# A change to a kernel

A Trainium2 kernel in raw Bass. Each change is traced through the code before it is run; then its result is given, and at the end why.

## The inputs

From the reference program:

~~~python
kernel_name = 'mk_metaformer_d1_conv_nchw256_r2_66d7ad'
_drawn_inputs = setup_inputs
def setup_inputs(seed: int=0):
    np.random.seed(seed)
    _w = jnp.asarray
    def _rec_inputs():
        import jax
        import jax.numpy as jnp
        _gk = jax.random.key(seed)
        x = -0.000125 + 0.9999 * jax.random.normal(jax.random.fold_in(_gk, 1), (32, 128, 32, 32), jnp.float32)
        return x
    x = _rec_inputs()
    def _L0_conv_setup():
        import jax, jax.numpy as jnp
        from jax import lax
        import numpy as np
        K = 3
        PAD = 1
        STRIDE = 1
        key = jax.random.key(seed)
        ks = jax.random.split(key, 6)
        b, c, h, w = (32, 128, 32, 32)
        dim = 128
        x = jax.random.normal(ks[0], (b, c, h, w), dtype=jnp.float32)
        w1 = jax.random.normal(ks[1], (dim * K * K, dim), dtype=jnp.float32) * 0.02
        b1 = jax.random.normal(ks[2], (dim * K * K,), dtype=jnp.float32) * 0.02
        w2 = jax.random.normal(ks[3], (dim * K * K, dim), dtype=jnp.float32) * 0.02
        b2 = jax.random.normal(ks[4], (dim * K * K,), dtype=jnp.float32) * 0.02
        bias = jnp.zeros((dim,), dtype=jnp.float32)
        return {'x': x, 'w1': w1, 'b1': b1, 'w2': w2, 'b2': b2, 'bias': bias}
    _L0_conv_all = _L0_conv_setup()
    _L0_conv_in = {k: v for k, v in _L0_conv_all.items() if k in ('w1', 'b1', 'w2', 'b2', 'bias')}
    del _L0_conv_all
    def _L0_ffn_setup():
        import jax, jax.numpy as jnp
        import numpy as np
        TOP_K = 2
        key = jax.random.key(seed)
        ks = jax.random.split(key, 4)
        B, L, D, H, E = (8, 2048, 128, 512, 8)
        s = 0.02
        return {'x': jax.random.normal(ks[0], (B, L, D), jnp.float32), 'Wg': jax.random.normal(ks[1], (D, E), jnp.float32) * s, 'bg': jnp.zeros((E,), jnp.float32), 'W1': jax.random.normal(ks[2], (E, D, H), jnp.float32) * s, 'b1': jnp.zeros((E, H), jnp.float32), 'W2': jax.random.normal(ks[3], (E, H, D), jnp.float32) * s, 'b2': jnp.zeros((E, D), jnp.float32)}
    _L0_ffn_all = _L0_ffn_setup()
    _L0_ffn_in = {k: v for k, v in _L0_ffn_all.items() if k in ('Wg', 'bg', 'W1', 'b1', 'W2', 'b2')}
    del _L0_ffn_all
    return {'x': x, 'L0_conv_w1': _L0_conv_in['w1'], 'L0_conv_b1': _L0_conv_in['b1'], 'L0_conv_w2': _L0_conv_in['w2'], 'L0_conv_b2': _L0_conv_in['b2'], 'L0_conv_bias': _L0_conv_in['bias'], 'L0_ffn_Wg': _L0_ffn_in['Wg'], 'L0_ffn_bg': _L0_ffn_in['bg'], 'L0_ffn_W1': _L0_ffn_in['W1'], 'L0_ffn_b1': _L0_ffn_in['b1'], 'L0_ffn_W2': _L0_ffn_in['W2'], 'L0_ffn_b2': _L0_ffn_in['b2']}
def setup_inputs(seed=0):
    import zlib
    import numpy as np
    out = dict(_drawn_inputs(seed))
    spreads = {'L0_conv_bias': (0.0, 0.33),
     'L0_ffn_bg': (0.0, 0.741),
     'L0_ffn_b1': (0.0, 0.8),
     'L0_ffn_b2': (0.0, 0.467)}
    factors = {'L0_ffn_Wg': 3.31, 'L0_ffn_W1': 6.1, 'L0_ffn_W2': 5.562}
    for name, (base, spread) in spreads.items():
        noise = np.random.default_rng([zlib.crc32(name.encode()), seed]).standard_normal(out[name].shape)
        drawn = base * np.exp(spread * noise) if base else spread * noise
        out[name] = jnp.asarray(drawn.astype(out[name].dtype))
    for name, factor in factors.items():
        out[name] = (out[name] * factor).astype(out[name].dtype)
    return out
~~~

## The kernel

This version passes the check below. Parts that the changes do not touch are left out, as marked.

~~~python
from contextlib import ExitStack
import concourse.bass as bass
from concourse import mybir
ALU = mybir.AluOpType
ACT = mybir.ActivationFunctionType
AX_X = mybir.AxisListType.X
F32 = mybir.dt.float32
F16 = mybir.dt.float16
BF16 = mybir.dt.bfloat16
I32 = mybir.dt.int32
U32 = mybir.dt.uint32
P = 128
TAPS = 9
# ... lines 14 to 19 left out
class Chain:
    def __init__(self, eng, sem, per_round):
        self.eng, self.sem, self.per_round, self.base, self.n = eng, sem, per_round, 0, 0
    def begin(self, n):
        self.base, self.n = n * self.per_round, 0
    def begin_at(self, base):
        self.base, self.n = base, 0
    def mark(self, ins):
        self.n += 1
        ins.then_inc(self.sem, 1)
    def wait(self):
        self.eng.wait_ge(self.sem, self.base + self.n)
    def link(self, ins):
        self.mark(ins)
        self.wait()
    def end(self):
        assert self.n == self.per_round, (self.n, self.per_round)
def conv_moe_block(nc, x, conv_w1, conv_b1, conv_w2, conv_b2, conv_bias, Wg, bg, W1, b1, W2, b2, out):
    NIMG, C, HH, WW = x.shape
    PIX = HH * WW
    NBLK = PIX // P
    NTOK = NIMG * PIX
    E, D, H = W1.shape
# ... lines 43 to 45 left out
    assert C == P and D == P and NBLK * P == PIX
    NU, NB2 = NIMG // 2, 2 * NBLK
    assert NIMG % 8 == 0
    CENTER = TAPS // 2
    PE_TAPS = (CENTER, 1, 3, 5)
    N_PE = len(PE_TAPS)
    MORE = 7
    G = E + 1
# ... lines 54 to 59 stand in the diff
    UP_A = 2
    NUP = UP_A * (2 * E - UP_A - 1) // 2
    NREG = max(NUP, NPAIR - NUP)
    T = 2 * P
    TB = T // P
    CAP = NTOK + 2 * T
    OFF = [a * (2 * E - a - 1) // 2 for a in range(E - 1)]
    NT = (NTOK + NPAIR * (T - 1)) // T
    NT_COLS = -(-NT // P)
    KS = 32
    QF = (NIMG // 2) * KS
# ... lines 71 to 75 left out
    assert 4 * NBLK == KS and KS >= NPAIR and PIX == 4 * QTR
    RW = D + 5
    W_LO, W_HI, ID, NMR, RSTD = range(D, D + 5)
    O_1H, O_1L, O_2, O_B2 = 0, H, 2 * H, 4 * H
    EW = 4 * H + D
    RING = 12
# ... lines 82 to 87 stand in the diff
    x_v = x.rearrange("n c h w -> n c (h w)")
    out_v = out.rearrange("n c h w -> n c (h w)")
    row = lambda v, n: v.rearrange("(a n) -> a n", a=1)
    with ExitStack() as ctx:
        def sb(name, shape, dt=F32, held=ctx):
            return held.enter_context(nc.sbuf_tensor(name, shape, dt))
        def psum(name, cols):
            return ctx.enter_context(nc.psum_tensor(name, [P, cols], F32))
        def sem(name):
            return ctx.enter_context(nc.semaphore(name))
# ... lines 98 to 100 left out
        ident = sb("ident", [P, P])
# ... lines 102 to 111 left out
        stage = sb("stage", [P, E * H])
# ... lines 113 to 130 left out
        psA = psum("psA", 1024)
# ... lines 132 to 138 left out
        s_load = sem("weights_loaded")
        s_stage = sem("stage_loaded")
        s_const = sem("constants_made")
        s_ones, s_centre = sem("ones_made"), sem("centre_w_made")
        s_high2 = sem("w2_high")
        s_b2, s_b1 = sem("b2_loaded"), sem("b1_negated")
        s_high, s_low = sem("weights_high"), sem("weights_low")
        s_shift = sem("w1_centred")
        s_setup_pe = sem("setup_products")
        s_setup_act, s_setup_low = sem("setup_act"), sem("setup_low")
        pool16_ready = sem("pool16_ready")
        s_setup_dve = sem("setup_dve")
        x_in = [sem(f"x_in{j}") for j in range(4)]
        xc_ready, sq_ready, var_ready, ln_ready, sd_ready = map(sem, ("xc_ready", "sq_ready", "var_ready", "ln_ready", "sd_ready"))
        l_ready, sum_ready = sem("l_ready"), sem("sum_ready")
        tap_ready, z_ready, ez_ready, taps_ready, diag_ready, conv_ready = map(
            sem, ("tap_ready", "z_ready", "ez_ready", "taps_ready", "diag_ready", "conv_ready"))
        cv_ready, x_used, x1_ready = map(sem, ("cv_ready", "x_used", "x1_ready"))
        tok_ready, stat_ready, ssq_ready, tln_ready, rstd_ready, kept = map(
            sem, ("tok_ready", "stat_ready", "ssq_ready", "tln_ready", "rstd_ready", "kept"))
        lg_ready, gap_ready, e2_ready, pairs_ready, rank_ready, idx_ready = map(
            sem, ("lg_ready", "gap_ready", "e2_ready", "pairs_ready", "rank_ready", "idx_ready"))
        rank_read, routed_ready = sem("rank_read"), sem("routed_ready")
        rows_out = [sem(f"rows_out{j}") for j in range(5)]
        ch_tap, ch_win, ch4, chb = map(sem, ("dve_tap_logits", "dve_window", "dve_s4", "dve_b"))
        tab_ready, tab_turned, tab_in, padded, need_ready = map(sem, ("tab_ready", "tab_turned", "tab_in", "padded", "need_ready"))
        row_in = [sem(f"row_in{r}") for r in range(RING)]
        y_out = [sem(f"y_out{r}") for r in range(RING)]
        xn_done, row_seen = sem("xn_done"), sem("row_seen")
        xT_ready, xh_done, xl_done, h_ready, g_done, hi_dve, hi_act, lo_done, y_ready, ya_done, yt_done = map(
            sem, ("xT_ready", "xh_done", "xl_done", "h_ready", "g_done", "hi_dve", "hi_act", "lo_done", "y_ready",
                  "ya_done", "yt_done"))
        ye_in = [sem(f"ye_in{j}") for j in range(4)]
        yT_ready, o_ready = sem("yT_ready"), sem("o_ready")
        o_out = [sem(f"o_out{j}") for j in range(4)]
        yq_in = [sem(f"yq_in{c}") for c in range(4)]
        oq_out = [sem(f"oq_out{c}") for c in range(4)]
        oq_done = sem("oq_done")
# ... lines 177 to 179 left out
        taps = [sb(f"taps{p}", [P, TAPS, 2]) for p in range(2)]
# ... lines 181 to 189 left out
        pos = sb("pos", [P, NB2, NPAIR])
        hist = sb("hist", [P, (NU + 1) * NPAIR])
        idx = [sb(f"idx{p}", [P, NB2], I32) for p in range(3)]
        zero28 = sb("zero28", [P, NPAIR])
        cw_flat = cw[:, :, :].rearrange("p a k -> p (a k)")
        up_to, new, tend, jump = (cw_flat[:, a:a + n] for a, n in ((0, QF + KS), (QF + KS, QF), (2 * QF + KS, QF), (3 * QF + KS, QF)))
        base_i = sb("base_i", [P, NPAIR], I32)
        tp, tst, trow, ta, tb_, tt1, down_, tq, over = (sb(n, [P, NT_COLS]) for n in ("tp", "tst", "trow", "ta", "tb", "tt1", "grows_down", "queue_at", "over"))
        tq_i = sb("tq_i", [P, NT_COLS], I32)
        past = sb("past", [P, NT_COLS, E - 2])
        off_k, off_step = sb("off_k", [P, E - 2]), sb("off_step", [P, E - 2])
        tab = sb("tab", [1, NT_COLS * P], I32)
        need = sb("need", [1, 2], I32)
        tab_off = sb("tab_off", [1, NT_COLS * P * 2], I32)
        phase_a = ExitStack()
        xb = [sb(f"xb{j}", [P, PIX], held=phase_a) for j in range(4)]
        sq = sb("sq", [P, PIX], held=phase_a)
        lnv = sb("lnv", [P, PIX], held=phase_a)
        sd = sb("sd", [P, PIX], held=phase_a)
        seen, spare = lnv[:, 0:NU * NPAIR], lnv[:, QF:QF + NU * NPAIR].bitcast(I32)
# ... lines 210 to 222 stand in the diff
        xh = [sb(f"xh{q}", [P, T], F16) for q in range(4)]
        xl = [sb(f"xl{q}", [P, T], F16) for q in range(4)]
        g = [sb(f"g{side}", [P, HS * T]) for side in range(2)]
        gh = [[sb(f"gh{side}{q}", [P, HS * T], F16) for q in range(2)] for side in range(2)]
        gl = [[sb(f"gl{side}{q}", [P, HS * T], F16) for q in range(2)] for side in range(2)]
        ya = [sb(f"ya{q}", [P, TB, 2 * D]) for q in range(4)]
        yt = [sb(f"yt{r}", [P, TB, D]) for r in range(RING)]
        yq = [sb(f"yq{c}", [P, 2, D]) for c in range(4)]
# ... lines 231 to 239 left out
        class Step:
# ... lines 241 to 245 left out
            def count(self, stage, per, more):
                return per * 2 * self.t + (per * (self.r - (stage - 1)) + more)
            def turns(self, stage):
                return self.t + (self.r - (stage - 1)) // 2
            def next(self):
                return Step(self.t + self.r, 1 - self.r)
            def slot(self, stage):
                return (self.r - (stage - 1)) % 2
            def last(self, stage):
# ... lines 255 to 260 stand in the diff
                step(Step(s // 2, s % 2))
            with eng.Fori(FIRST // 2, LAST // 2, 1) as t:
                for r in range(2):
                    step(Step(t, r))
            for s in range(LAST, NU):
# ... lines 266 to 275 left out
        def pad(eng, k):
# ... lines 277 to 283 left out
            eng.dma_start(rows_dram[bass.ds(first, T), :].rearrange("(p b) f -> p b f", b=TB), pad_rows[:, :, :]).then_inc(padded, 16)
        block = ctx.enter_context(nc.Block())
        @block.sync
        def _(sp):
            for free in oq_out:
                sp.sem_inc(free, 16)
            sp.sem_inc(oq_done, 2)
            def load(n, q):
                sp.dma_start(xb[q][:, :], x_v[n] if isinstance(n, int) else x_v[bass.ds(n, 1)].rearrange("a c m -> (a c) m")).then_inc(x_in[q], 16)
# ... lines 293 to 301 left out
            ):
                sp.dma_start(dst, src).then_inc(s_load, 16)
            for j in range(1, 4):
                load(j, j)
            sp.dma_start(stage_2, W2.rearrange("e (s p) d -> p e s d", p=P)).then_inc(s_stage, 16)
            sp.wait_ge(s_const, 1)
            b2_flat = b2.rearrange("(a e) d -> a (e d)", a=1)
            sp.dma_start(b2st[0:1, :], b2_flat).then_inc(s_b2, 16)
            sp.dma_start(b2st[32:33, :], b2_flat).then_inc(s_b2, 16)
            sp.wait_ge(s_low, 1)
            sp.dma_start(stage_1, W1.rearrange("e d h -> d e h")).then_inc(s_stage, 16)
            with sp.Fori(0, NIMG // 4 - 1, 1) as t:
                for j in range(4):
                    sp.wait_ge(x_used, 4 * t + j + 1)
                    load(4 * t + j + 4, j)
            sp.wait_ge(tab_ready, 1)
            for k in range(NPAIR // 2 + 1):
                pad(sp, k)
            sp.wait_ge(tab_in, 1)
            for j, turns in enumerate((NU // 2, NU // 2, NU // 2 - 1, NU // 2 - 1)):
                sp.wait_ge(rows_out[j], 16 * NBLK * turns)
            sp.wait_ge(need_ready, 1)
            need_rows = sp.value_load(need[0:1, 0:1], min_val=16, max_val=16 * NB2)
            need_pads = sp.value_load(need[0:1, 1:2], min_val=16, max_val=16 * (NPAIR + 1))
            def load_rows(first, r):
                sp.dma_start(rt[r][:, :, :], rows_dram[bass.ds(first, T), :].rearrange("(p b) f -> p b f", b=TB)).then_inc(row_in[r], 16)
            def load_quarter(c, n):
                sp.dma_start(yq[c][:, :, :], y_img[bass.ds(n, 1), :, 2 * c:2 * c + 2, :].rearrange("a p b d -> (a p) b d")).then_inc(yq_in[c], 16)
            def store_quarter(c, n):
                sp.dma_start(out_v[bass.ds(n, 1), :, c * QTR:(c + 1) * QTR].rearrange("a c m -> (a c) m"), oq[c][:, :]).then_inc(oq_out[c], 16)
            def load_image(n):
                j = n % 4
                sp.dma_start(ye[j][:, :, :], y_img[n]).then_inc(ye_in[j], 16)
            def turnover(j, r, t):
                if not isinstance(j, int) or j < NT:
                    first = sp.value_load(tab[0:1, j:j + 1] if isinstance(j, int) else tab[0:1, bass.ds(j, 1)], min_val=0, max_val=NREG * CAP)
                sp.wait_ge(y_out[r], 16 * TB * t)
# ... lines 339 to 342 left out
                if not isinstance(j, int) or 0 <= j - lag < NQ:
                    sp.wait_ge(oq_done, j - lag + 3)
                    store_quarter(c, n)
                c, n = (r - Q_SP) % 4, 3 * t + (r - Q_SP) // 4
                if not isinstance(j, int) or 0 <= j - Q_SP < NQ:
                    if not isinstance(j, int) or j - Q_SP >= 4:
                        sp.wait_ge(xT_ready, j - Q_SP + Q_PE)
                    load_quarter(c, n)
            for r in range(RING):
                first = sp.value_load(tab[0:1, r:r + 1], min_val=0, max_val=NREG * CAP)
# ... lines 353 to 361 stand in the diff
                    sp.wait_ge(y_out[r], 16 * TB * t)
                    load_rows(first, r)
            for j in range(Q_SP, Q_SP + RING):
                turnover(j, j % RING, j // RING)
            with sp.Fori(Q_SP // RING + 1, ROUNDS, 1) as t:
# ... lines 367 to 375 left out
            for j in range(4):
                sp.wait_ge(o_out[j], 16)
                sp.wait_ge(oq_out[j], 16 + 16 * (NQ // 4))
        @block.gpsimd
        def _(pool):
            gp = nc.gpsimd
            gp.memset(ones[:, :], 1.0)
            gp.memset(mean_w[:, :], 1.0 / C)
            gp.memset(eps_c[:, :], LN_C_EPS).then_inc(s_ones, 1)
            pool.wait_ge(s_ones, 1)
            gp.affine_select(out=ident[:, :], in_=ones[:, :], compare_op=ALU.is_equal, fill=0.0, base=0,
                             pattern=[[-1, P]], channel_multiplier=1).then_inc(s_ones, 1)
            gp.memset(b2st[:, :], 0.0).then_inc(s_const, 1)
            for j in range(4):
                gp.memset(lp[j][:, :, :], 0.0)
            gp.memset(ones_b[:, :], 1.0)
# ... lines 392 to 397 stand in the diff
            for p, pair in enumerate((0, 1, NU - 1)):
                gp.iota(rows[p][:, :, ID].rearrange("p (k b) -> p k b", k=2).bitcast(I32), [[PIX, 2], [1, NBLK]], base=(2 * pair - 4) * PIX,
                        channel_multiplier=NBLK)
            gp.memset(pad_rows[:, :, :], 0.0)
            gp.iota(desc[:, :], [[-1, E]], base=E, channel_multiplier=0, allow_small_or_imprecise_dtypes=True)
            gp.iota(tile_no[:, :], [[P, NT_COLS]], base=0, channel_multiplier=1, allow_small_or_imprecise_dtypes=True)
            gp.iota(pair_base[:, :], [[1, NPAIR]], base=0, channel_multiplier=0,
                    allow_small_or_imprecise_dtypes=True).then_inc(s_const, 1)
            pool.wait_ge(s_const, 2)
            gp.iota(pad_rows[:, :, ID].bitcast(I32), [[0, TB]], base=NTOK, channel_multiplier=1)
            gp.affine_select(out=tri[:, :], in_=ones[:, :], compare_op=ALU.is_gt, fill=0.0, base=0,
                             pattern=[[1, P]], channel_multiplier=-1).then_inc(s_const, 1)
# ... lines 410 to 414 left out
            def scatter(p):
# ... lines 416 to 420 left out
                for b in range(NB2):
                    gp.indirect_dma_start(rows_dram, bass.IndirectOffsetOnAxis(ap=idx[p][:, b:b + 1].bitcast(U32), axis=0),
                                          rows[p][:, b, :], None).then_inc(rows_out[2 * p + b // NBLK if p < 2 else 4], 16)
# ... lines 424 to 428 left out
            def normalise(j, r, t):
                q = r % 4
                pool.wait_ge(row_in[r % RING], 16 * (t + r // RING + 1))
                if not isinstance(j, int) or j >= 4:
                    pool.wait_ge(xT_ready, j - 3)
                pool.sem_inc(row_seen, 1)
                for b in range(TB):
                    last = gp.tensor_scalar(xn[q][:, b, :], rt[r % RING][:, b, 0:D], rt[r % RING][:, b, RSTD:RSTD + 1],
                                            rt[r % RING][:, b, NMR:NMR + 1], ALU.mult, ALU.add)
                last.then_inc(xn_done, 1)
            def finish(j, r):
                pool.wait_ge(ya_done, 2 * j + 2)
                gp.tensor_tensor(yt[r][:, :, :], ya[r % 4][:, :, 0:D], ya[r % 4][:, :, D:2 * D], ALU.add).then_inc(yt_done, 1)
                pool.reg_alu(tiles, tiles, 1, ALU.add)
                pool.wait_ge(s_const, 3)
                pool.wait_ge(yt_done, tiles)
# ... lines 445 to 451 stand in the diff
                finish(j, j)
            with pool.Fori(1, ROUNDS - 1, 1) as t:
                for r in range(RING):
                    normalise(RING * t + r + AHEAD, r + AHEAD, t)
                    finish(RING * t + r, r)
            for j in range(RING * (ROUNDS - 1), NT):
                if j + AHEAD < NT:
                    normalise(j + AHEAD, (j + AHEAD) % RING, (j + AHEAD) // RING)
                finish(j, j % RING)
        @block.scalar
        def _(act):
            sc_ = nc.scalar
            act.wait_ge(s_ones, 1)
            sc_.add_instruction(mybir.InstLoadActFuncSet(name=nc.get_next_instruction_name(), act_func_set_id=EXP_LN_TABLES, ins=[], outs=[]))
            def high_taps(n):
                act.wait_ge(s_setup_pe, n + 1)
                sc_.activation(cwT[:, n // 3, 3 * (n % 3):3 * (n % 3) + 3, 0, :], psT[:, (n % 2) * HALF:(n % 2) * HALF + 3 * P].rearrange("p (k c) -> p k c", c=P),
                               ACT.Copy, scale=(2 * (n // 3) - 1) * WSCALE).then_inc(s_setup_act, 1)
            def gate_bias():
                act.wait_ge(s_setup_pe, 7)
                sc_.activation(bgb[:, :], psG[:, 64:64 + E], ACT.Copy).then_inc(s_setup_act, 1)
            def high_w2(first, end):
                if first == 0:
                    act.wait_ge(s_stage, 16)
                for e in range(first, end):
                    sc_.activation(w2_e[:, e, :, 0, :], stage_2[:, e, :, :], ACT.Copy, scale=WSCALE).then_inc(s_high2, 1)
            def high_b2():
                act.wait_ge(s_b2, 32)
                sc_.activation(b2_e, b2st[:, :].rearrange("p (e d) -> p e d", e=E), ACT.Copy, scale=WSCALE).then_inc(s_high, 2)
            def square(st_, k):
# ... lines 482 to 484 left out
                sc_.activation(sq[:, :], psA[:, :], ACT.Square).then_inc(sq_ready, 1)
            def inv_std(st_, k, h):
# ... lines 487 to 489 left out
                sc_.activation(lnv[:, cols], psVar, ACT.Ln, bias=eps_c[:, :]).then_inc(ln_ready, 1)
# ... lines 491 to 493 left out
                sc_.activation(sd[:, cols], lnv[:, cols], ACT.Exp, scale=-0.5).then_inc(sd_ready, 1)
            def sum_up(st_, k):
                act.wait_ge(l_ready, st_.count(1, 2, k + 1))
                sc_.activation(img(sq), inner(2 * st_.slot(1) + k), ACT.Copy, scale=1.0 / PIX, accum_out=pooled[st_.slot(1)][:, 0, k:k + 1]).then_inc(sum_ready, 1)
            def diagonals(st_, k):
# ... lines 499 to 505 stand in the diff
                last.then_inc(diag_ready, 1)
            def take(st_, k, h):
                act.wait_ge(conv_ready, st_.count(2, 4, 2 * k + h + 1))
                if not st_.fixed or 2 * st_.t + st_.r > 1:
                    act.wait_ge(x_used, st_.count(2, 2, k - 1))
                sc_.activation(cv[k][:, h * HALF:(h + 1) * HALF], psConv, ACT.Identity, bias=conv_b[:, :], scale=1.0).then_inc(cv_ready, 1)
            def token_std(st_, k):
# ... lines 513 to 526 left out
                sc_.activation(tln[:, :], ssq[:, :], ACT.Ln, bias=eps_t[:, :], scale=1.0 / D).then_inc(tln_ready, 1)
                act.wait_ge(tln_ready, n)
                sc_.activation(rstd[st_.slot(3)][:, k * NBLK:(k + 1) * NBLK], tln[:, :], ACT.Exp, scale=-0.5).then_inc(rstd_ready, 1)
            def keep(st_, k):
                p = st_.row_slot(3)
                if not st_.fixed or (st_.turns(3) > 0 and not st_.last(3)):
                    act.wait_ge(rows_out[2 * p + k], 16 * NBLK * st_.turns(3))
# ... lines 534 to 538 left out
                sc_.activation(rows[p][:, blks, RSTD], rstd[st_.slot(3)][:, blks], ACT.Copy, scale=2.0).then_inc(kept, 1)
            def weights_of(st_):
                act.wait_ge(gap_ready, st_.count(4, 1, 1))
                sc_.activation(e2[:, :, :], gaps[:, :, :], ACT.Exp).then_inc(e2_ready, 1)
            def high_w1(first, end):
                for e in range(first, end):
                    act.wait_ge(s_shift, e + 1)
                    sc_.activation(wall_e[:, e, O_1H:O_1L], shift_bank[e], ACT.Copy, scale=WSCALE).then_inc(s_high, 1)
            def step(st_):
# ... lines 548 to 553 left out
                for k in range(2):
# ... lines 555 to 582 left out
                    if k == 1 and st_.on(1):
                        act.wait_ge(z_ready, st_.count(1, 1, 1))
                        sc_.activation(ez[:, :, :], zd[:, :, :], ACT.Exp).then_inc(ez_ready, 1)
# ... lines 586 to 597 left out
            s16, s17, s18 = LAST_STEPS
# ... lines 599 to 610 left out
            token_std(s17, 0)
            keep(s17, 0)
            high_w1(0, 4)
            token_std(s17, 1)
            keep(s17, 1)
            high_w1(4, 5)
            weights_of(s18)
            act.wait_ge(tab_ready, 1)
# ... lines 619 to 624 stand in the diff
                    act.wait_ge(h_ready, 4 * j - 12)
                sc_.activation(xh[r % 4][:, :], psA[:, 512 * (r % 2):512 * (r % 2) + T], ACT.Copy).then_inc(xh_done, 1)
            def out_quarter(j, r):
                c, m = r % 4, j - Q_PE
                act.wait_ge(xT_ready, j + 4)
                act.wait_ge(oq_out[c], 4 * j - 4 * c - 4 * Q_PE + 16)
                sc_.activation(oq[c][:, :], psA[:, 512 * ((r + 3) % 2) + T:512 * ((r + 3) % 2) + T + QTR], ACT.Copy).then_inc(oq_done, 1)
            def gelu(j, side, r):
                q = r % 2
                for n in range(2):
# ... lines 635 to 638 left out
                    sc_.activation(g[side][:, cols], hbank[side][:, cols], ACT.Gelu, scale=1.0 / WSCALE).then_inc(g_done, 1)
                for n in range(1 - side, 2):
# ... lines 641 to 644 left out
                    sc_.activation(gh[side][q][:, cols], g[side][:, cols], ACT.Copy).then_inc(hi_act, 1)
# ... lines 646 to 675 left out
        def _(pe):
            te = nc.tensor
            def turn_weights(n):
# ... lines 679 to 682 left out
                for m in range(3):
                    a, tap = divmod(3 * n + m, TAPS)
                    last = te.transpose(psT[:, (n % 2) * HALF + m * P:(n % 2) * HALF + (m + 1) * P], cw[:, a, tap * P:(tap + 1) * P], ident[:, :])
                last.then_inc(s_setup_pe, 1)
            def gate_products():
                te.matmul(psG[:, 64:64 + E], ones[0:1, :], bgrow[:, :], start=True, stop=True)
                te.matmul(psG[:, 128:128 + E], mean_w[:, :], wg[:, :], start=True, stop=True).then_inc(s_setup_pe, 1)
# ... lines 690 to 699 left out
            def variance(st_, k, h):
# ... lines 701 to 704 left out
                te.matmul(psVar, mean_w[:, :], sq[:, h * HALF:(h + 1) * HALF], start=True, stop=True).then_inc(var_ready, 1)
# ... lines 706 to 731 left out
            def conv(st_, k, h, m):
                j = 2 * st_.slot(2) + k
                if m == 0:
                    if h == 0:
                        pe.wait_ge(diag_ready, st_.count(2, 4, 2 * k + 1))
                    if not st_.fixed or st_.count(2, 4, 2 * k + h) > 0:
# ... lines 738 to 748 stand in the diff
                if st_.on(2):
                    pe.wait_ge(z_ready, st_.count(2, 1, 1))
                elif st_.count(4, 1, 0) > 0:
                    pe.wait_ge(rank_read, st_.count(4, 1, 0))
                n = NPAIR
                te.matmul(psR[:, 0:R_CNT], tri_b[:, :], pairs[:, :, :].rearrange("p b k -> p (b k)"), start=True, stop=False, skip_group_check=True)
                for n, src in ((1, pairs), (2, by2), (4, by4), (8, by8)):
                    pair_of = psR[:, 0:R_CNT].rearrange("p (c t u k) -> p t c u k", t=2, u=n, k=NPAIR)
# ... lines 757 to 808 left out
            def centre_w1(first, end):
                for e in range(first, end):
                    te.matmul(shift_bank[e], centre_w[:, :], stage_1[:, e, :], start=True, stop=False)
                    te.matmul(shift_bank[e], ident[0:E, e:e + 1].broadcast_to([E, P]), b1n[:, :], start=False, stop=True).then_inc(s_shift, 1)
# ... lines 813 to 826 stand in the diff
            pe.wait_ge(s_stage, 32)
            pe.wait_ge(s_b1, 1)
            pe.wait_ge(l_ready, NIMG)
            pe.wait_ge(cv_ready, 2 * NIMG)
            centre_w1(0, 4)
            turn(s17, 1)
# ... lines 833 to 836 left out
            pe.wait_ge(rank_read, NU)
            centre_w1(7, E)
            pe.wait_ge(tab_ready, 2)
            pe.wait_ge(s_low, 4)
            n = NT_COLS * P
# ... lines 842 to 849 stand in the diff
                at = 2 * j
                pe.load(off[r % 4] + off[r % 4 + 1], tab_off[0:1, at:at + 4] if isinstance(j, int) else tab_off[0:1, bass.ds(at, 4)])
            def weights(r, side):
                return pe.snap(off[r % 4][side], min_val=0, max_val=(E - 1) * EW)
            def turn_rows(j, r):
                pe.wait_ge(xn_done, j + 1)
# ... lines 856 to 884 left out
            def down(j, side, r):
# ... lines 886 to 902 left out
                bias = wall[:, bass.ds(w + O_B2, D)]
# ... lines 904 to 948 left out
        def _(dve):
            v = nc.vector
            dve.wait_ge(s_ones, 2)
            v.tensor_tensor(centre_w[:, :], ident[:, :], mean_w[:, :], ALU.subtract).then_inc(s_centre, 1)
            def low_taps(n):
# ... lines 954 to 956 left out
                v.scalar_tensor_tensor(out=part[:, :, 1, :], in0=psT[:, (n % 2) * HALF:(n % 2) * HALF + 3 * P].rearrange("p (k c) -> p k c", c=P),
                                       scalar=(2 * (n // 3) - 1) * WSCALE, in1=part[:, :, 0, :], op0=ALU.mult, op1=ALU.subtract).then_inc(s_setup_low, 1)
            def setup():
# ... lines 960 to 964 left out
                v.tensor_scalar(pair_base[:, NUP:NPAIR], pair_base[:, NUP:NPAIR], float(CAP), float(CAP * (1 - NUP) - 1), ALU.mult, ALU.add).then_inc(s_setup_dve, 1)
                dve.wait_ge(s_setup_dve, 1)
                v.tensor_copy(hist[:, 0:NPAIR], pair_base[:, :])
            def gate_weights():
                dve.wait_ge(s_setup_act, 7)
                v.tensor_tensor(cbd[:, :], cb[:, 1, :], cb[:, 0, :], ALU.subtract)
                v.tensor_scalar(b1n[:, :], b1r[:, :], 1.0 / D, None, ALU.mult).then_inc(s_b1, 1)
# ... lines 972 to 980 left out
            def low_b2():
                dve.wait_ge(s_high, 2)
                v.scalar_tensor_tensor(out=b2low[:, :].rearrange("p (e d) -> p e d", e=E), in0=b2st[:, :].rearrange("p (e d) -> p e d", e=E), scalar=WSCALE, in1=b2_e, op0=ALU.mult, op1=ALU.subtract).then_inc(s_setup_dve, 1)
# ... lines 984 to 987 left out
            c_win = Chain(dve, ch_win, len(DVE_TAPS) - 1)
            c4 = Chain(dve, ch4, 24)
            def norm(st_, k):
# ... lines 991 to 994 left out
                v.tensor_tensor_reduce(inner(j), img(psA), img(sd), 1.0, LEAST, ALU.mult, ALU.max, pooled[st_.slot(1)][:, 1, k:k + 1]).then_inc(l_ready, 1)
# ... lines 996 to 1018 left out
            def add_image(st_, k):
                j = 2 * st_.slot(2) + k
                dve.wait_ge(cv_ready, st_.count(2, 4, 2 * k + 2))
                v.tensor_tensor(x1[j][:, :], cv[k][:, :], xb[j][:, :], ALU.add).then_inc(x_used, 1)
            def window(st_, stage, k, first, end):
                j, n = 2 * st_.slot(stage) + k, st_.count(stage, 2, k)
# ... lines 1025 to 1036 stand in the diff
            def shifts(st_):
                p = st_.slot(3)
                dve.wait_ge(rstd_ready, st_.count(3, 2, 2))
                v.tensor_tensor(nmr[p][:, :], neg[p][:, :, E], rstd[p][:, :], ALU.mult)
                v.scalar_tensor_tensor(out=lg[:, :, :], in0=neg[p][:, :, 0:E], scalar=-1.0, in1=spread(rstd[p]), op0=ALU.mult, op1=ALU.mult).then_inc(lg_ready, 1)
# ... lines 1042 to 1074 left out
            def place(st_):
# ... lines 1076 to 1081 left out
                v.tensor_tensor(after, now, psR[:, R_CNT:R_CNT + NPAIR], ALU.add).then_inc(rank_read, 1)
            def own_places(st_):
                c4.mark(v.tensor_tensor(pos[:, :, :], pos[:, :, :], pairs[:, :, :], ALU.mult))
            def number(st_):
# ... lines 1086 to 1089 left out
                if not st_.fixed or (st_.turns(4) > 0 and not st_.last(4)):
                    for k in range(2):
                        dve.wait_ge(rows_out[2 * st_.slot(4) + k], 16 * NBLK * st_.turns(4))
                v.scalar_tensor_tensor(out=idx[st_.row_slot(4)][:, :], in0=idf[:, :], scalar=-1.0, in1=idf[:, :], op0=ALU.mult, op1=ALU.max).then_inc(idx_ready, 1)
            def weigh(st_):
# ... lines 1095 to 1102 left out
                v.tensor_scalar(r_[:, :, ID].bitcast(I32), r_[:, :, ID].bitcast(I32), 4 * PIX, None, ALU.add).then_inc(routed_ready, 1)
                c4.end()
            N_DVE = len(DVE_TAPS)
# ... lines 1106 to 1149 left out
            def low_w1(first, end):
                for e in range(first, end):
                    dve.wait_ge(s_high, 2 + e + 1)
                    v.scalar_tensor_tensor(out=wall_e[:, e, O_1L:O_2], in0=shift_bank[e], scalar=WSCALE, in1=wall_e[:, e, O_1H:O_1L], op0=ALU.mult, op1=ALU.subtract).then_inc(s_low, 1)
            cb_ = Chain(dve, chb, 0)
            def tiles_up_to(first, end):
                link = cb_.link
                n = (end - first) * NPAIR
                some, some_i = seen[:, 0:n], spare[:, 0:n]
                if first == 0:
                    link(v.memset(up_to, 0.0))
                link(v.tensor_tensor(some.rearrange("p (s k) -> p s k", k=NPAIR), hist[:, (first + 1) * NPAIR:(end + 1) * NPAIR].rearrange("p (s k) -> p s k", k=NPAIR),
                                     pair_base[:, :].unsqueeze(1).broadcast_to([P, end - first, NPAIR]), ALU.subtract))
                link(v.scalar_tensor_tensor(out=some, in0=some, scalar=-1.0, in1=some, op0=ALU.mult, op1=ALU.max))
                link(v.tensor_scalar(some, some, float(T - 1), None, ALU.add))
# ... lines 1165 to 1180 stand in the diff
            second_choice(s16)
            window(s16, 3, 1, 0, N_DVE)
            place(s16)
            own_places(s16)
# ... lines 1185 to 1191 stand in the diff
            add_image(s16, 1)
            window(s17, 3, 1, 0, 1)
            place(s17)
# ... lines 1195 to 1203 stand in the diff
            second_choice(s18)
            place(s18)
            own_places(s18)
            number(s18)
            weigh(s18)
            link = cb_.link
            dve.wait_ge(idx_ready, NU)
            v.tensor_copy(base_i[:, :], hist[:, NU * NPAIR:(NU + 1) * NPAIR]).then_inc(tab_ready, 1)
# ... lines 1212 to 1218 left out
            link(v.tensor_scalar(tq[:, :], tst[:, :], float(JUMP // 2), None, ALU.add))
# ... lines 1220 to 1222 left out
            link(v.tensor_scalar(tq_i[:, :], tq_i[:, :], KS - 1, None, ALU.bitwise_and))
            link(v.scalar_tensor_tensor(out=tst[:, :], in0=tq[:, :], scalar=float(-JUMP), in1=tst[:, :], op0=ALU.mult, op1=ALU.add))
            link(v.tensor_copy(tp[:, :], tq_i[:, :]))
            link(v.tensor_scalar(over[:, :], tq[:, :], float(QF), float(NREG * CAP // T), ALU.is_ge, ALU.mult))
# ... lines 1227 to 1232 stand in the diff
            link(v.scalar_tensor_tensor(out=trow[:, :], in0=down_[:, :], scalar=float((CAP - T - NUP * CAP) // T), in1=trow[:, :], op0=ALU.mult, op1=ALU.add))
            link(v.tensor_tensor(trow[:, :], trow[:, :], over[:, :], ALU.max))
            link(v.tensor_scalar(trow[:, :], trow[:, :], float(NREG * CAP // T), None, ALU.min))
            starts = lambda t: t[:, :].unsqueeze(1).broadcast_to([P, NT_COLS, E - 2])
            link(v.tensor_tensor(past[:, :, :], tp[:, :].unsqueeze(2).broadcast_to([P, NT_COLS, E - 2]), starts(off_k), ALU.is_ge))
            link(v.tensor_reduce(ta[:, :], past[:, :, :], AX_X, ALU.add))
            link(v.tensor_tensor(past[:, :, :], past[:, :, :], starts(off_step), ALU.mult))
            link(v.tensor_reduce(tb_[:, :], past[:, :, :], AX_X, ALU.add))
            link(v.tensor_tensor(tb_[:, :], tb_[:, :], tp[:, :], ALU.add))
            v.tensor_scalar(tb_[:, :], tb_[:, :], 1.0, float(E - 1), ALU.add, ALU.min).then_inc(tab_ready, 1)
            low_w1(4, 5)
            dve.wait_ge(tab_turned, 1)
            n = NT_COLS * P
            v.tensor_scalar(tab[:, :], psA[0:1, 0:n], float(T), None, ALU.mult)
# ... lines 1247 to 1252 stand in the diff
                v.tensor_tensor(xl[r % 4][:, :], psA[:, 512 * (r % 2):512 * (r % 2) + T], xh[r % 4][:, :], ALU.subtract).then_inc(xl_done, 1)
            def split(j, side, r):
                q = r % 2
                if not isinstance(j, int) or j >= 2:
# ... lines 1257 to 1266 left out
            def combine(j, side, r):
                slot, q = r % RING, r % 4
# ... lines 1269 to 1328 left out
~~~

## The check

Each version is built for the chip and then run in the instruction-level simulator with its race detector on. The run must end, and the outputs must be finite and agree with the reference within bounds. A version can fail by a data race, a semaphore race, a deadlock, NaN or inf, wrong values, a read of memory that it has not written, or a refusal by the build. The simulator fills memory that was never written with NaN and refuses most reads of bytes that still belong to an earlier tile. The race detector takes semaphore waits and drains, with what follows from them, as order. Queue order serves between TensorE's matmuls and transposes, except in the row-tile case below; on another engine it does not order a compute instruction's write after an earlier compute instruction's read, whatever the distance. It also counts as data races, when nothing orders them, two engines on one PSUM bank and 32-partition quadrant, reads included; two matmuls from different row tiles of one tiling mode into one bank and quadrant; and two Pool instructions in which different Q7 cores both read or both write the same 16 partitions, the cores being counted from each operand's start partition. A wait on an engine's compute instruction covers its earlier compute instructions. Most reads of SBUF or PSUM bytes last written under another tensor's name are refused, padding included.

## Change 1, to the kernel above

~~~diff
--- before.py
+++ after.py
@@ -54,6 +54,8 @@
     DVE_TAPS = [k for k in range(TAPS) if k not in PE_TAPS]
     taps_pe = (PE_TAPS + (MORE,), PE_TAPS)
     taps_dve = ([k for k in DVE_TAPS if k != MORE], DVE_TAPS)
+    last_pe = (PE_TAPS + (MORE, 0), PE_TAPS + (MORE,))
+    last_dve = tuple([k for k in range(TAPS) if k not in taken] for taken in last_pe)
     NPAIR = E * (E - 1) // 2
     TURN_1 = 5
     TURN_0 = 6
@@ -82,6 +84,7 @@
     ROUNDS = NT // RING
     BODY = 4
     AHEAD = 5
+    EARLY = 4
     assert RING % BODY == 0 and BODY % 4 == 0 and ROUNDS > 2
     rows_dram = nc.dram_tensor("rows_by_pair", [NREG * CAP + T, RW], F32).ap()
     y_dram = nc.dram_tensor("token_out", [NTOK, D], F32).ap()
@@ -210,13 +213,14 @@
         sel = lnv[:, QF:2 * QF]
         lp = [sb(f"lp{j}", [P, PH, PW], held=phase_a) for j in range(4)]
         x1 = [sb(f"x1_{j}", [P, PIX], held=phase_a) for j in range(4)]
-        diag = [sb(f"diag{k}", [P, len(taps_pe[k]), P], held=phase_a) for k in range(2)]
+        diag = [sb(f"diag{k}", [P, len(last_pe[k]), P], held=phase_a) for k in range(2)]
         cv = [sb(f"cv{k}", [P, PIX], held=phase_a) for k in range(2)]
         rows = [sb(f"rows{p}", [P, NB2, RW], held=phase_a) for p in range(3)]
         turn_w = sb("turn_w", [P, P + G], held=phase_a)
         wgc = turn_w[:, P:P + G]
         neg = [sb(f"neg{p}", [P, NB2, G], held=phase_a) for p in range(2)]
         fit, fits = sb("fit", [P, NPAIR], held=phase_a), sb("fits", [P, 1], held=phase_a)
+        list_no = sb("list_no", [P, NPAIR], held=phase_a)
         phase_a.close()
         rt = [sb(f"rt{r}", [P, TB, RW]) for r in range(RING)]
         xn = [sb(f"xn{q}", [P, TB, D]) for q in range(4)]
@@ -255,6 +259,8 @@
                 return self.fixed and 2 * self.t + self.r - (stage - 1) == NU - 1
             def row_slot(self, stage):
                 return 2 if self.last(stage) else self.slot(stage)
+        pe_taps = lambda st_, k: last_pe[k] if st_.last(2) else taps_pe[k]
+        dve_taps = lambda st_, stage, k: last_dve[k] if st_.last(stage) else taps_dve[k]
         LAST_STEPS = [Step(s // 2, s % 2) for s in range(NU, NU + 3)]
         def run_steps(eng, step):
             for s in range(FIRST):
@@ -353,9 +359,10 @@
                 if r == 0:
                     sp.wait_ge(rows_out[4], need_rows)
                     sp.wait_ge(padded, need_pads)
+                if r == EARLY:
+                    sp.wait_ge(rows_out[4], 16 * NB2)
+                    sp.wait_ge(padded, 16 * (NPAIR + 1))
                 load_rows(first, r)
-            sp.wait_ge(rows_out[4], 16 * NB2)
-            sp.wait_ge(padded, 16 * (NPAIR + 1))
             with sp.Fori(1, Q_SP // RING, 1) as t:
                 for r in range(RING):
                     first = sp.value_load(tab[0:1, bass.ds(RING * t + r, 1)], min_val=0, max_val=NREG * CAP)
@@ -392,6 +399,7 @@
             gp.memset(eps_t[:, :], LN_T_EPS)
             gp.memset(bias_sel[:, :], 0.0)
             gp.memset(zero28[:, :], 0.0)
+            gp.iota(list_no[:, :], [[1, NPAIR]], base=0, channel_multiplier=0, allow_small_or_imprecise_dtypes=True)
             for s in range(1, E - 1):
                 gp.memset(off_k[:, s - 1:s], float(OFF[s]))
                 gp.memset(off_step[:, s - 1:s], float(1 - OFF[s] + OFF[s - 1]))
@@ -445,7 +453,9 @@
                 for b in range(TB):
                     gp.indirect_dma_start(y_dram, bass.IndirectOffsetOnAxis(ap=rt[r][:, b, ID:ID + 1].bitcast(U32), axis=0),
                                           yt[r][:, b, :], None, bounds_check=NTOK - 1, oob_is_err=False).then_inc(y_out[r], 16)
-            for j in range(AHEAD):
+            pool.wait_ge(xn_done, EARLY)
+            pool.sem_inc(row_seen, EARLY)
+            for j in range(EARLY, AHEAD):
                 normalise(j, j, 0)
             for j in range(RING):
                 normalise(j + AHEAD, j + AHEAD, 0)
@@ -499,7 +509,7 @@
                 act.wait_ge(taps_ready, st_.count(2, 1, 1))
                 if not st_.fixed or 2 * st_.t + st_.r > 1:
                     act.wait_ge(conv_ready, st_.count(2, 4, 2 * k - 2))
-                for m, tap in enumerate(taps_pe[k]):
+                for m, tap in enumerate(pe_taps(st_, k)):
                     last = sc_.activation(diag[k][:, m, :], ident[:, :], ACT.Copy, scale=taps[st_.slot(2)][:, tap, k:k + 1])
                     if m == 1:
                         last.then_inc(diag_ready, 1)
@@ -619,6 +629,11 @@
             for k in range(NPAIR // 2 + 1, NPAIR + 1):
                 pad(act, k)
             high_w1(5, E)
+            for j in range(EARLY):
+                act.wait_ge(row_in[j], 16)
+                for b in range(TB):
+                    last = sc_.activation(xn[j][:, b, :], rt[j][:, b, 0:D], ACT.Identity, bias=rt[j][:, b, NMR:NMR + 1], scale=rt[j][:, b, RSTD:RSTD + 1])
+                last.then_inc(xn_done, 1)
             def high(j, r):
                 act.wait_ge(xT_ready, j + 1)
                 if not isinstance(j, int) or j >= 4:
@@ -738,11 +753,11 @@
                         pe.wait_ge(cv_ready, st_.count(2, 4, 2 * k + h))
                 if m == 2 and h == 0:
                     pe.wait_ge(diag_ready, st_.count(2, 4, 2 * k + 2))
-                dy, dx = divmod(taps_pe[k][m], 3)
+                dy, dx = divmod(pe_taps(st_, k)[m], 3)
                 y = dy + h * HH // 2
                 ins = te.matmul(psConv.rearrange("p (h w) -> p h w", w=WW), diag[k][:, m, :], lp[j][:, y:y + HH // 2, dx:dx + WW],
-                                start=(m == 0), stop=(m == len(taps_pe[k]) - 1))
-                if m == len(taps_pe[k]) - 1:
+                                start=(m == 0), stop=(m == len(pe_taps(st_, k)) - 1))
+                if m == len(pe_taps(st_, k)) - 1:
                     ins.then_inc(conv_ready, 1)
             def ranks(st_):
                 pe.wait_ge(pairs_ready, st_.count(4, 1, 1))
@@ -813,14 +828,14 @@
             run_steps(pe, step)
             s16, s17, s18 = LAST_STEPS
             turn(s16, 0)
-            for m in range(len(taps_pe[0])):
+            for m in range(len(last_pe[0])):
                 conv(s16, 0, 0, m)
             ranks(s16)
-            for m in range(len(taps_pe[0])):
+            for m in range(len(last_pe[0])):
                 conv(s16, 0, 1, m)
             turn(s16, 1)
             for h in range(2):
-                for m in range(N_PE):
+                for m in range(len(last_pe[1])):
                     conv(s16, 1, h, m)
             turn(s17, 0)
             ranks(s17)
@@ -842,8 +857,10 @@
             for at, col in ((psA[0:1, 0:n], trow), (psA[0:1, HALF:HALF + n], ta), (psA[0:1, HALF + n:HALF + 2 * n], tb_)):
                 for c in range(NT_COLS):
                     last = te.matmul(at[:, c * P:(c + 1) * P], col[:, c:c + 1], ident[:, :], start=True, stop=True)
+            last = te.matmul(psA[0:1, n:n + P], fits[:, :], ident[:, :], start=True, stop=True)
             last.then_inc(tab_turned, 1)
             pe.wait_ge(tab_in, 1)
+            pe.wait_ge(need_ready, 1)
             pe.wait_ge(s_low, 2 + E)
             off = [[pe.alloc_register(f"off{q}{side}") for side in range(2)] for q in range(4)]
             def experts(j, r):
@@ -1025,12 +1042,15 @@
                 if first == 0:
                     c_win.begin_at(st_.count(stage, len(taps_dve[0]) + len(taps_dve[1]) - 2, k * (len(taps_dve[0]) - 1)))
                     dve.wait_ge(x_used, n + 1)
+                tap_list = dve_taps(st_, stage, k)
+                if st_.last(stage):
+                    c_win.base = st_.count(stage, len(taps_dve[0]) + len(taps_dve[1]) - 2, k * (len(last_dve[0]) - 1))
                 for m in range(first, end):
-                    dy, dx = divmod(taps_dve[k][m], 3)
+                    dy, dx = divmod(tap_list[m], 3)
                     ins = v.scalar_tensor_tensor(out=img(x1[j]), in0=lp[j][:, dy:dy + HH, dx:dx + WW],
-                                                 scalar=taps[st_.slot(stage)][:, taps_dve[k][m], k:k + 1],
+                                                 scalar=taps[st_.slot(stage)][:, tap_list[m], k:k + 1],
                                                  in1=img(x1[j]), op0=ALU.mult, op1=ALU.add)
-                    if m < len(taps_dve[k]) - 1:
+                    if m < len(tap_list) - 1:
                         c_win.link(ins)
                     else:
                         ins.then_inc(x1_ready, 1)
@@ -1165,16 +1185,19 @@
                 link(v.tensor_copy(some_i, some))
                 link(v.tensor_scalar(some_i, some_i, T.bit_length() - 1, None, ALU.arith_shift_right))
                 link(v.tensor_copy(up_to[:, KS * (first + 1):KS * (end + 1)].rearrange("p (s k) -> p s k", k=KS)[:, :, 0:NPAIR], some_i.rearrange("p (s k) -> p s k", k=NPAIR)))
-            def first_tiles():
+            def whole_tiles():
                 link = cb_.link
-                begun, whole = seen[:, 0:NPAIR], seen[:, (NU - 2) * NPAIR:(NU - 1) * NPAIR]
-                link(v.tensor_scalar(fit[:, :], whole, float(2 * T - 1), None, ALU.is_ge))
-                link(v.scalar_tensor_tensor(out=fit[:, :], in0=begun, scalar=float(T), in1=fit[:, :], op0=ALU.is_ge, op1=ALU.mult))
-                link(v.scalar_tensor_tensor(out=fit[:, :], in0=begun, scalar=float(2 * T - 1), in1=fit[:, :], op0=ALU.is_le, op1=ALU.mult))
+                whole = seen[:, (NU - 2) * NPAIR:(NU - 1) * NPAIR]
+                link(v.scalar_tensor_tensor(out=fit[:, :], in0=list_no[:, :], scalar=tp[:, 0:1], in1=whole, op0=ALU.is_equal, op1=ALU.mult))
                 link(v.tensor_reduce(fits[:, :], fit[:, :], AX_X, ALU.add))
-                link(v.tensor_scalar(fits[:, :], fits[:, :], float(NPAIR), None, ALU.is_ge))
-                v.tensor_scalar(need[:, 0:1], fits[0:1, :], float(16 - 16 * NB2), float(16 * NB2), ALU.mult, ALU.add)
-                v.tensor_scalar(need[:, 1:2], fits[0:1, :], float(-16 * NPAIR), float(16 * (NPAIR + 1)), ALU.mult, ALU.add).then_inc(need_ready, 1)
+                link(v.tensor_scalar(fit[:, 0:1], tt1[:, 0:1], float(T), float(2 * T - 1), ALU.mult, ALU.add))
+                link(v.tensor_tensor(fits[:, :], fits[:, :], fit[:, 0:1], ALU.is_ge))
+            def needs():
+                link = cb_.link
+                link(v.tensor_reduce(fit[0:1, 0:1], psA[0:1, NT_COLS * P:NT_COLS * P + EARLY], AX_X, ALU.add))
+                link(v.tensor_scalar(fit[0:1, 1:2], fit[0:1, 0:1], float(EARLY), None, ALU.is_ge))
+                v.tensor_scalar(need[:, 0:1], fit[0:1, 1:2], float(16 - 16 * NB2), float(16 * NB2), ALU.mult, ALU.add)
+                v.tensor_scalar(need[:, 1:2], fit[0:1, 1:2], float(-16 * NPAIR), float(16 * (NPAIR + 1)), ALU.mult, ALU.add).then_inc(need_ready, 1)
             run_steps(dve, step)
             s16, s17, s18 = LAST_STEPS
             first_choice(s16)
@@ -1185,7 +1208,7 @@
             number(s16)
             weigh(s16)
             add_image(s16, 0)
-            window(s16, 2, 0, 0, N_DVE - 1)
+            window(s16, 2, 0, 0, len(last_dve[0]))
             shifts(s16)
             first_choice(s17)
             second_choice(s17)
@@ -1195,9 +1218,8 @@
             own_places(s17)
             number(s17)
             weigh(s17)
-            window(s17, 3, 1, 1, N_DVE)
+            window(s17, 3, 1, 1, len(last_dve[1]))
             tiles_up_to(0, NU - 1)
-            first_tiles()
             low_w1(0, 4)
             shifts(s17)
             first_choice(s18)
@@ -1227,6 +1249,7 @@
             link(v.tensor_scalar(trow[:, :], tp[:, :], float(CAP // T), None, ALU.mult))
             link(v.tensor_tensor(tt1[:, :], tile_no[:, :], tst[:, :], ALU.add))
             link(v.tensor_tensor(trow[:, :], trow[:, :], tt1[:, :], ALU.add))
+            whole_tiles()
             link(v.tensor_scalar(down_[:, :], tp[:, :], float(NUP), None, ALU.is_ge))
             link(v.tensor_tensor(tt1[:, :], tt1[:, :], down_[:, :], ALU.mult))
             link(v.scalar_tensor_tensor(out=trow[:, :], in0=tt1[:, :], scalar=-2.0, in1=trow[:, :], op0=ALU.mult, op1=ALU.add))
@@ -1247,6 +1270,7 @@
             for side in range(2):
                 last = v.tensor_scalar(tab_off[:, :].rearrange("a (n s) -> a n s", s=2)[:, :, side], psA[0:1, HALF + side * n:HALF + (side + 1) * n], float(EW), None, ALU.mult)
             last.then_inc(tab_in, 1)
+            needs()
             low_w1(5, E)
             def low(j, r):
                 dve.wait_ge(xh_done, j + 1)
~~~

### Trace

1. Hunks in order.
- Tap lists `last_pe`, `last_dve`; constant `EARLY = 4`.
- `diag[k]` grows to 6 and 5 taps; new `list_no` [P, 28], both in `phase_a`.
- `pe_taps`, `dve_taps` choose the lists by `st_.last(...)`.
- SP: the full waits on `rows_out[4]` and `padded` move to r == 4.
- Pool: iota into `list_no`; `normalise` for tiles 0 to 3 becomes a wait on `xn_done` and `sem_inc(row_seen, EARLY)`.
- ACT: `diagonals` uses the chosen list; four normalisations write `xn[0..3]` and increment `xn_done`.
- PE: `conv` counts; a matmul of `fits` into `psA[0:1, n:n+P]`; a wait on `need_ready`.
- DVE: `window` list and `c_win.base`; `first_tiles` becomes `whole_tiles` and `needs`; call sites.

2. Tap split. `PE_TAPS` is (4,1,3,5), so `DVE_TAPS` is [0,2,6,7,8]. For the last pair, k=0 has PE (4,1,3,5,7,0) and DVE [2,6,8]; k=1 has PE (4,1,3,5,7) and DVE [0,2,6,8]. Each set covers nine taps once. `last(2)` needs 2t+r-1 == 15, which is step 16; `last(3)` is step 17. Loop steps are not fixed and keep the old lists. `window(s16, 3, 1, 0, N_DVE)` is pair 14 and still has five taps. All stages of pair 15 therefore agree on the lists.

3. `diag_ready` and `conv_ready`. Does the longer list add increments? `diagonals` increments at m == 1 and on `last`, still two per image, and `conv` waits at m == 0 and m == 2. With six taps the stop falls at m == 5, and `conv_ready` is incremented once per half. The call loops run `len(last_pe[0])` and `len(last_pe[1])`. The ACT calls at step 16 are left out, but they go through the changed function. `diag` has exactly 6 and 5 slots. The counts close.

4. `c_win`. Fifteen earlier pairs give 15·7 = 105 increments. For s16 = Step(8,0), stage 2, k=0, `count` is 112-7 = 105; three taps make two links, reaching 107. For s17 = Step(8,1), stage 3, k=1, `begin_at` first gives 108, then the override gives 112-7+2 = 107 with n = 0. The first tap links to 108. The second call, first = 1, recomputes 107 and keeps n = 1, so it waits for 109 and 110, and m = 3 increments `x1_ready`. No wait exceeds the increments issued, so the suspected off-by-one closes on the override line.

5. `list_no`. Pool writes it before the `pair_base` iota that carries the second `s_const` increment. DVE modifies `pair_base` in `setup`; the wait line there is left out, but that use needs the same increment, and a wait on an engine's compute instruction covers its earlier compute instructions. Its last reader is `whole_tiles`. The memory is given to later tiles after `phase_a.close()`; their first fill is `load_rows`, behind `need_ready`, which follows `whole_tiles`.

6. `whole_tiles`. NTOK = 32768, T = 256, NT = 39908 // 256 = 155, NT_COLS = 2, NU = 16. `seen` slot 14 holds hist[15] minus base, absolute, plus 255. Is it still alive later? `seen` is lnv[0:448] and slot 14 is columns 392 to 419; `sel` and `spare` start at 512. A last call of `tiles_up_to`, if it stands in the omitted lines, needs only columns 0 to 27. No printed line overwrites it.
 The test is count+255 >= 256·tt1+511, that is count >= 256(tt1+1): the tile is full before the last pair. `tt1` is read before `down_` scales it, and the same count serves lists growing down. `fit` and `fits` rewrites are each behind a `link`, so same-engine write-after-read is ordered.

7. The PE matmul. `fits` is [128,1], stationary; `ident` streams 128 columns. The output is psA[0, 256:384], inside bank 0, beside columns 0:256. Does `start=True` harm the earlier results? The Trainium skill's PSUM page says it clears bits and not data, and nothing accumulates there afterwards. `fits` precedes `tab_ready` 2 on DVE, for which PE waits. `tab_turned` now hangs on the final matmul, and matmuls complete in program order.

8. Bank 0 afterwards. DVE reads psA[0:1, 256:260] in `needs`, after `tab_in` has been incremented. Could PE start transposing rows into that bank before this read? `pe.wait_ge(need_ready, 1)` blocks it, and `need_ready` rides on the last DVE instruction after the reduce. ACT's `high` waits for `xT_ready`, which PE raises later still. No bank conflict.

9. Deadlock. `needs` waits on nothing beyond `tab_turned`, which PE gives after `tab_ready` 2 and `s_low` 4; `low_w1(0, 4)` precedes both. `needs` stands before `low_w1(5, E)`. SP then loads tiles 0 to 3. At r == 4 it waits for all scatters and 29 pads; ACT issues its pads before its `row_in` waits. ACT's `high_w1(5, E)` also comes before them and waits only for PE products. PE waits for `s_low`, which DVE feeds from those copies. No cycle.

10. `xn_done` has two incrementing engines. ACT makes 1 to 4 in order; Pool passes `pool.wait_ge(xn_done, EARLY)` before its first increment, so a PE wait for 5 can be met only by Pool. Pool `normalise(4)` writes `xn[0]` after `xT_ready` 1, hence after PE has read ACT's data. `finish(0..3)` uses `rt` for scatter offsets: Pool's wait on `xn_done` carries ACT's `row_in` waits. Reuse of `rt[0..3]` waits for `y_out`, which follows ACT's reads through PE and `finish`. `row_seen` rises after ACT has seen all four; the next `row_in` increments stay ordered through SP's wait on `y_out[r]`.

11. ACT operands. `Identity` with a [P,1] `bias` and `scale` from SBUF is legal per the Trainium skill's ScalarE page, which gives scale·in+bias; that equals x·RSTD + NMR. `sc_.activation` with `Identity` already runs in `take`.

12. The short path. If four tiles are full, `need_rows` is 1·(16-256)+256 = 16 and `need_pads` is 464-448 = 16; otherwise 256 and 464, within the `value_load` bounds. Can early loads meet the last scatter? The four tiles hold only rows placed by pairs 0 to 14, waited for through `rows_out[0..3]`; pads start at the final counts. Different DMAs can satisfy a wait of 16, but the data needed does not rest on it. How the detector judges such a partial wait is the open point; the old code had it for a stricter condition.
 `rows[2]` may still be a DMA source. By the printed order it lies above 90 KiB in the phase, while `rt` and `xn` occupy the first 17 KiB or so. `diag` pushes `rows` upward by 1024 bytes, the safe direction.

13. Space grows by about 1.1 KiB in phase A; the total cannot be formed.

14. No certain fault was found. The riskiest new access is the DVE read of psA bank 0 in `needs`, closed by `pe.wait_ge(need_ready, 1)`; next is the shared `xn_done`, closed by Pool's wait for 4. What remains is the partial wait for 16 on the early path and the omitted lines. The forecast is a pass.

Verdict before the run: it passes the check (chance of passing: 80 in 100).

### Result

The version failed with a semaphore race.

~~~text
SemaphoreRace: SP (I-371) waits for semaphore $154 rows_out4 >= 16, which can be met by Pool (I-1913) (incremented it to 16) and also by Pool (I-1958) (incremented it to 256): on hardware the wait may pass after either.
~~~

## Trying a fix

Step 12 left this partial wait open. `need_rows` is 16 in this run, so `needs` found four full tiles. `scatter` sends NB2 = 16 indirect DMAs, each adding 16 to `rows_out[4]`; I-1913 brings it to 16, I-1958 to 256. Nothing orders their completions, and the later increments follow neither SP's wait nor the first increment. The `needs` line writing 16, with its looser condition, set it off. `padded` >= 16 has the same slip among 29 unordered pads. The gate needs ordered increments. `need_ready` can serve: DVE raises it to 1; Pool, after both full counts and that 1, raises it to 2; SP waits for 1 or 2. Pool suits because its next work, tile 4, needs those counts anyway.

~~~diff
--- before.py
+++ after.py
@@ -328,6 +328,5 @@
                 sp.wait_ge(rows_out[j], 16 * NBLK * turns)
             sp.wait_ge(need_ready, 1)
-            need_rows = sp.value_load(need[0:1, 0:1], min_val=16, max_val=16 * NB2)
-            need_pads = sp.value_load(need[0:1, 1:2], min_val=16, max_val=16 * (NPAIR + 1))
+            need_step = sp.value_load(need[0:1, 0:1], min_val=1, max_val=2)
             def load_rows(first, r):
                 sp.dma_start(rt[r][:, :, :], rows_dram[bass.ds(first, T), :].rearrange("(p b) f -> p b f", b=TB)).then_inc(row_in[r], 16)
@@ -358,6 +357,5 @@
                 first = sp.value_load(tab[0:1, r:r + 1], min_val=0, max_val=NREG * CAP)
                 if r == 0:
-                    sp.wait_ge(rows_out[4], need_rows)
-                    sp.wait_ge(padded, need_pads)
+                    sp.wait_ge(need_ready, need_step)
                 if r == EARLY:
                     sp.wait_ge(rows_out[4], 16 * NB2)
@@ -454,4 +452,8 @@
                     gp.indirect_dma_start(y_dram, bass.IndirectOffsetOnAxis(ap=rt[r][:, b, ID:ID + 1].bitcast(U32), axis=0),
                                           yt[r][:, b, :], None, bounds_check=NTOK - 1, oob_is_err=False).then_inc(y_out[r], 16)
+            pool.wait_ge(rows_out[4], 16 * NB2)
+            pool.wait_ge(padded, 16 * (NPAIR + 1))
+            pool.wait_ge(need_ready, 1)
+            pool.sem_inc(need_ready, 1)
             pool.wait_ge(xn_done, EARLY)
             pool.sem_inc(row_seen, EARLY)
@@ -1197,6 +1199,5 @@
                 link(v.tensor_reduce(fit[0:1, 0:1], psA[0:1, NT_COLS * P:NT_COLS * P + EARLY], AX_X, ALU.add))
                 link(v.tensor_scalar(fit[0:1, 1:2], fit[0:1, 0:1], float(EARLY), None, ALU.is_ge))
-                v.tensor_scalar(need[:, 0:1], fit[0:1, 1:2], float(16 - 16 * NB2), float(16 * NB2), ALU.mult, ALU.add)
-                v.tensor_scalar(need[:, 1:2], fit[0:1, 1:2], float(-16 * NPAIR), float(16 * (NPAIR + 1)), ALU.mult, ALU.add).then_inc(need_ready, 1)
+                v.tensor_scalar(need[:, 0:1], fit[0:1, 1:2], -1.0, 2.0, ALU.mult, ALU.add).then_inc(need_ready, 1)
             run_steps(dve, step)
             s16, s17, s18 = LAST_STEPS
~~~

The increment to 2 follows Pool's wait for 1, so waits for 1 by SP, PE and Pool cannot race with it; a wait for 2 carries both full counts. Pool waits before `xn_done`, and neither the scatters, the pads nor `needs` depends on SP's loads, so no cycle appears. No semaphore or space is added. The early loads, now reached beside unfinished scatters, may still expose a data race or an overlap with live `phase_a` bytes. A pass is likely. Chance of passing: 75 in 100.

The patched version passed the check.

The pass confirms that the gate removes the race with the early loads kept; the patched version was not run on a chip. Since the failing run had `need_rows` at 16, this one likely took the value 1; the branch that waits for 2 was likely not exercised. Pool's added waits stand before tile 4, which needed both counts already; they also hold back `pool.sem_inc(row_seen, EARLY)`. That the scatters precede them rests on left-out lines.

## Why change 1 failed

The check lists a semaphore race as a failure of its own: an increment that a wait did not count, and that can meet it in place of a counted one, must come after the wait or after the increments counted. The passing kernel had the same wait, likely protected only because `first_tiles` tested all 28 lists and so probably gave the full count.

A chip would likely be unharmed: on the short path the early loads rest on the full waits for `rows_out[0]` to `rows_out[3]`, and on that path the repaired kernel waits for none of the last scatters before those loads. The Trainium skill's DMA page warns that a partial count does not tell which bytes have landed, but no data here depends on it. The patch therefore removes the semaphore race, and likely mends no value that a chip would have got wrong.

The trace in hindsight. Step 12 stopped short where it wrote "Different DMAs can satisfy a wait of 16, but the data needed does not rest on it." That answers a data race and leaves the semaphore race unanswered. It then called the detector's judgement "the open point", and step 14's forecast of a pass was wrong.

The remark "the old code had it for a stricter condition" was true but no protection, because this change relaxed the condition from all 28 lists to four tiles. The patched version keeps that relaxed condition.

To carry over. For a wait for at least a count, whether the count is fixed or loaded at run time, list every increment that the wait does not count. Each that can meet the wait in place of a counted one must be ordered after the wait or after the increments that the wait counted; such a one that is ordered after neither is a semaphore race under this check, even if no data depends on the wait.
